# A change to a kernel

A Trainium2 kernel in Tile for eight cores. Each change is traced through the code before it is run; then its result is given, and at the end why.

## The inputs

From the reference program:

~~~python
kernel_name = 'mk_adj_resnorm_d1_adj_r2_8c29f2'
_drawn_inputs = setup_float32
def setup_float32(seed: int=0):
    np.random.seed(seed)
    _w = jnp.asarray
    def _rec_inputs():
        import jax
        import jax.numpy as jnp
        _gk = jax.random.key(0)
        x = -0.000929 + 1 * jax.random.normal(jax.random.fold_in(_gk, 1), (1354, 128), jnp.float32)
        _a = jax.random.bernoulli(jax.random.fold_in(_gk, 2), 0.00295421, (1354, 1354))
        _af = _a.astype(jnp.float32)
        adj = _af
        return (x, adj)
    x, adj = _rec_inputs()
    def _L0_gnn_setup():
        import jax, jax.numpy as jnp
        import numpy as np
        N = 4096
        F_IN = 128
        FILTERS = 128
        EDGE_PROB = 0.004
        key = jax.random.key(0)
        k_x, k_a, k_w1, k_w2, k_w3 = jax.random.split(key, 5)
        x = jax.random.normal(k_x, (N, F_IN), dtype=jnp.float32)
        A = (jax.random.uniform(k_a, (N, N)) < EDGE_PROB).astype(jnp.float32)
        scale = 1.0 / np.sqrt(F_IN)
        W1 = jax.random.normal(k_w1, (F_IN, FILTERS), dtype=jnp.float32) * scale
        W2 = jax.random.normal(k_w2, (F_IN, FILTERS), dtype=jnp.float32) * scale
        W3 = jax.random.normal(k_w3, (F_IN, FILTERS), dtype=jnp.float32) * scale
        return {'x': x, 'A': A, 'W1': W1, 'W2': W2, 'W3': W3}
    _L0_gnn_all = _L0_gnn_setup()
    _L0_gnn_in = {k: v for k, v in _L0_gnn_all.items() if k in ('W1', 'W2', 'W3')}
    del _L0_gnn_all
    return {'x': x, 'adj': adj, 'L0_gnn_W1': _L0_gnn_in['W1'], 'L0_gnn_W2': _L0_gnn_in['W2'], 'L0_gnn_W3': _L0_gnn_in['W3']}
def setup_float32(seed=0):
    import zlib
    import numpy as np
    out = dict(_drawn_inputs(seed))
    spreads = {}
    factors = {}
    for name, (base, spread) in spreads.items():
        noise = np.random.default_rng([zlib.crc32(name.encode()), seed]).standard_normal(out[name].shape)
        drawn = base * np.exp(spread * noise) if base else spread * noise
        out[name] = jnp.asarray(drawn.astype(out[name].dtype))
    for name, factor in factors.items():
        out[name] = (out[name] * factor).astype(out[name].dtype)
    return out
def setup_inputs():
    return {k: jnp.asarray(v).astype(jnp.bfloat16) for k, v in setup_float32(0).items()}
~~~

## The kernel

This version passes the check below.

~~~python
import concourse.bass as bass
from concourse import mybir
N, F, C = 1354, 128, 8
J = (6, 5)
Q = (15, 16)
R = (Q[0] * J[0], Q[1] * J[1])
START = (0, N - C * R[1])
K = (START[1] // J[0], C * Q[1])
OFF = (0, 128)
W = 256
H = (0, 64, F)
BF = mybir.dt.bfloat16
FP = mybir.dt.float32
PSUM = bass.MemoryType.PSUM
GROUPS = [list(range(C))]
LOCAL = 13
def input_shard_spec():
    return {}
def kernel(tc, ins, outs):
    nc = tc.nc
    x, adj = ins["x"], ins["adj"]
    w = [ins["L0_gnn_W%d" % i] for i in (1, 2, 3)]
    out = outs[0]
    ACT = mybir.ActivationFunctionType
    ALU = mybir.AluOpType
    EN = mybir.EngineType
    AX = mybir.AxisListType
    def rows(src, c):
        return src[START[c]:START[c] + C * R[c], :]
    with (
        tc.sbuf_pool(name="sb", bufs=1) as sb,
        tc.tile_pool(name="pa", bufs=1, space=PSUM) as pa,
    ):
        wz = sb.tile([128, 512], BF, name="wz")
        ar = [sb.tile([R[t], N], BF, name="ar%d" % t) for t in range(2)]
        xs = [sb.tile([C * Q[c], J[c], F], BF, name="xs%d" % c) for c in range(2)]
        sel = [sb.tile([C * Q[c], Q[c]], BF, name="sel%d" % c) for c in range(2)]
        wt = [sb.tile([F, F], BF, name="w%d" % i) for i in range(3)]
        wc = [sb.tile([F, F], BF, name="wc%d" % i) for i in range(3)]
        at = [sb.tile([128, J[c], W], BF, name="at%d" % c) for c in range(2)]
        xt = [sb.tile([F, 128], BF, name="xt%d" % t) for t in range(2)]
        yp = [[sb.tile([R[t], H[h + 1] - H[h]], BF, name="yp%d_%d" % (t, h)) for h in range(2)] for t in range(2)]
        gp = [[sb.tile([C * Q[t], J[t], H[h + 1] - H[h]], BF, name="gp%d_%d" % (t, h)) for h in range(2)]
              for t in range(2)]
        gat = [[[sb.tile([C * Q[t], J[t], H[h + 1] - H[h]], BF, name="g%d_%d_%d" % (s, t, h)) for h in range(2)]
                for t in range(2)] for s in range(2)]
        y = [[[sb.tile([R[t], H[h + 1] - H[h]], BF, name="y%d_%d_%d" % (s, t, h)) for h in range(2)]
              for t in range(2)] for s in range(2)]
        yo = [sb.tile([R[t], F], BF, name="yo%d" % t) for t in range(2)]
        go = [sb.tile([C * Q[t], J[t], F], BF, name="go%d" % t) for t in range(2)]
        def tiles(src, c):
            return rows(src, c).rearrange("(m k) f -> m k f", k=J[c])
        nc.scalar.dma_start(out=xs[0][:], in_=tiles(x, 0))
        nc.scalar.dma_start(out=xs[1][:], in_=tiles(x, 1))
        nc.scalar.dma_start(out=wt[2][:], in_=w[2][:, :])
        pid = nc.sync.partition_id()
        base = [nc.s_assert_within(pid * R[t], 0, (C - 1) * R[t]) for t in range(2)]
        def own(src, t):
            return rows(src, t)[bass.ds(base[t], R[t]), :]
        cut = 128 * J[0]
        nc.sync.dma_start(out=ar[0][:, 0:cut], in_=own(adj, 0)[:, 0:cut])
        nc.sync.dma_start(out=ar[0][:, cut:N], in_=own(adj, 0)[:, cut:N])
        nc.sync.dma_start(out=ar[1][:], in_=own(adj, 1))
        ident = sb.tile([128, 128], BF, name="ident")
        nc.gpsimd.memset(ident[:], 0.0)
        masked = nc.gpsimd.affine_select(
            out=ident[:], in_=ident[:], compare_op=ALU.not_equal, fill=1.0, base=0,
            pattern=[[-1, 128]], channel_multiplier=1)
        pads = []
        for t in range(2):
            for u in range(2):
                pads.append(nc.gpsimd.memset(at[t][:, :, OFF[u] + R[u] - R[u] % 2:OFF[u] + 128], 0.0))
            pads.append(nc.gpsimd.memset(xt[t][:, R[t] - R[t] % 2:128], 0.0))
        w2_load = nc.gpsimd.dma_start(out=wt[1][:], in_=w[1][:, :])
        w1_load = nc.gpsimd.dma_start(out=wt[0][:], in_=w[0][:, :])
        chain = [masked] + pads + [w2_load, w1_load]
        for sooner, later in zip(chain, chain[1:]):
            tc.add_manual_dep(later.ins, sooner.ins.name, mybir.DependencyInfo(
                mybir.DependencyClass.NoSync, mybir.DependencyReason.SCHED_ONLY), reason="needed in this order")
        ws = [sb.tile([F, 1], FP, name="ws%d" % i) for i in range(3)]
        def minus_mean(i):
            wj = sb.tile([F, F], BF, name="wj%d" % i)
            nc.vector.tensor_scalar(wj[:], wt[i][:], -1.0 / F, None, op0=ALU.mult, op1=ALU.add, accum_out=ws[i][:])
        def center(i):
            nc.vector.tensor_scalar(wc[i][:], wt[i][:], ws[i][:], 1.0 / 3, op0=ALU.add, op1=ALU.mult)
        pwarm = pa.tile([128, 512], FP, name="f")
        def warm(n, width=128):
            for _ in range(n):
                nc.tensor.matmul(pwarm[:, 0:width], wz[:, 0:128], wz[:, 0:width], start=True, stop=True)
        shared = [gp[t][h][:] for h in range(2) for t in range(2)] + [gat[s][t][h][:] for s in range(2) for t in range(2) for h in range(2)] + [go[t][:] for t in range(2)]
        with (
            tc.manual_schedule(engines={EN.PE, EN.DVE, EN.Activation}),
            tc.collective(replica_groups=GROUPS, sems=len(shared), shared_outs=shared) as cc,
        ):
            def bcast(sem, dst, src, pattern, held=None, **sizes):
                inc = cc.remote_dma_broadcast_einops(
                    dst, src, remote_sem=cc.sems[sem], local_sem=cc.sems[LOCAL], repeat=pattern, sizes=sizes)
                sources.append(src)
                earlier, trigger = trigger_of.get(0), cc.last_trigger
                trigger_of[0] = trigger
                if earlier is not None:
                    tc.add_manual_dep(trigger.ins, earlier.ins.name, mybir.DependencyInfo(
                        mybir.DependencyClass.NoSync, mybir.DependencyReason.SCHED_ONLY), reason="pieces leave in this order")
                if held is not None:
                    held.append((inc, dst, trigger))
                    if len(held) < 2:
                        return trigger
                    wait = cc.wait_inc(cc.sems[sem], sum(i for i, _, _ in held), acquire=[d for _, d, _ in held])
                    for _, _, e in held:
                        tc.declare_no_dep(wait.ins, e.ins, reason="the arrival count covers the own rows")
                    return trigger
                wait = cc.wait_inc(cc.sems[sem], inc, acquire=[dst])
                tc.declare_no_dep(wait.ins, trigger.ins, reason="the arrival count covers the own rows")
                if sem >= 11:
                    tc.add_manual_dep(wait.ins, trigger.ins.name, mybir.DependencyInfo(
                        mybir.DependencyClass.NoSync, mybir.DependencyReason.SCHED_ONLY), reason="the send comes first")
                return trigger
            sent = {}
            trigger_of = {}
            sources = []
            def arrived(reader, key):
                tc.declare_no_dep(reader.ins, sent[key].ins, reason="the arrival count covers the own rows")
            def send(s, t, h):
                sent[s, t, h] = bcast(3 + 4 * s + 2 * t + h, gat[s][t][h][:], y[s][t][h][:],
                      "R (q k) f -> S (R q) k f", k=J[t])
            def columns(t, c, k):
                k0 = START[c] + k
                return ar[t][:, k0:k0 + 127 * J[c] + 1:J[c]]
            def turn(t, c, k0, k1, p, copy, between=()):
                n = R[t]
                for k in range(k0, k1):
                    nc.tensor.transpose(p[:, k - k0, 0:n], columns(t, c, k), ident[:n, :n])
                    for step in between:
                        step()
                    between = ()
                copy(at[c][:, k0:k1, OFF[t]:OFF[t] + n], p[:, 0:k1 - k0, 0:n])
            def bank(name):
                return pa.tile([128, 6, 128], BF, name=name)
            def own_features(t):
                p = pa.tile([128, J[t], Q[t]], FP, name="bc"[t])
                for k in range(J[t]):
                    nc.tensor.matmul(p[:, k, :], xs[t][:, k, :], sel[t][:], start=True, stop=True)
                copy = nc.vector.tensor_copy if t else nc.scalar.copy
                copy(xt[t][:, 0:R[t]].rearrange("f (q k) -> f k q", k=J[t]), p[:])
            held = []
            def share(t, h):
                sent["p", t, h] = bcast((t, 2)[h], gp[t][h][:], yp[t][h][:], "R (q k) f -> S (R q) k f",
                                        held=held if h else None, k=J[t])
            def third(t):
                p = pa.tile([128, F], FP, name="de"[t])
                if t == 0:
                    nc.tensor.matmul(p[:], xt[t][:], wt[2][:], start=True, stop=False)
                    nc.tensor.matmul(p[:], xt[t][:], low[:].to_broadcast([F, F]), start=False, stop=True)
                    for h in range(2):
                        nc.scalar.activation(yp[t][h][:], p[0:R[t], H[h]:H[h + 1]], ACT.Copy, scale=1.0 / 3)
                    share(0, 0)
                    return
                nc.tensor.matmul(p[:], xt[t][:], wc[2][:], start=True, stop=True)
                nc.scalar.copy(yp[t][0][:], p[0:R[t], H[0]:H[1]])
                share(1, 0)
                share(0, 1)
                def rest():
                    nc.vector.tensor_copy(yp[t][1][:], p[0:R[t], H[1]:H[2]])
                    share(1, 1)
                return rest
            def product(s, p, order, done, open_groups):
                for c, h, t, *ks in order:
                    f = slice(H[h], H[h + 1])
                    if c == 3:
                        nc.tensor.matmul(p(t, h), xt[t][:], wc[1][:, f], start=False, stop=False)
                        continue
                    for k in range(*(ks or (J[c],))):
                        if s == 0:
                            g, key = gp[c][h][0:K[c], k, :], ("p", c, h)
                        else:
                            g, key = gat[s - 1][c][h][0:K[c], k, :], (s - 1, c, h)
                        mm = nc.tensor.matmul(p(t, h), at[c][0:K[c], k, OFF[t]:OFF[t] + 128], g,
                                              start=not open_groups and c == 0 and k == 0,
                                              stop=(c == 1 and (s < 2 or h == 1) and k == J[c] - 1))
                        arrived(mm, key)
                    if c == 1 and k == J[c] - 1:
                        done(t, h)
            def piece(s, p):
                def leave(t, h):
                    nc.scalar.copy(y[s][t][h][:], p[h][t][0:R[t], :])
                    send(s, t, h)
                return leave
            nc.vector.memset(wz[:], 0.0)
            vid = nc.vector.partition_id()
            junk = sb.tile([128, 1], FP, name="junk")
            nc.vector.memset(junk[:], 1.0)
            nc.scalar.activation(junk[:], junk[:], ACT.Abs_reciprocal_sqrt)
            for c in range(2):
                first = nc.s_assert_within(vid * Q[c], 0, (C - 1) * Q[c])
                nc.vector.tensor_copy(sel[c][:], ident[0:C * Q[c], bass.ds(first, Q[c])])
            level = sb.tile([128, 128], BF, name="level")
            nc.vector.tensor_scalar(level[:], ident[:], -1.0 / F, None, op0=ALU.add)
            low = sb.tile([F, 1], BF, name="low")
            least = sb.tile([F, F], BF, name="least")
            nc.vector.tensor_scalar(least[:], wt[2][:], -1.0 / F, None, op0=ALU.mult, op1=ALU.add, accum_out=low[:])
            warm(5, 512)
            own_features(0)
            warm(1, 512)
            nc.vector.tensor_copy(ws[2][:], low[:])
            own_features(1)
            center(2)
            third(0)
            pf = [pa.tile([128, F], FP, name="gh"[t]) for t in range(2)]
            def residual(t):
                nc.tensor.matmul(pf[t][:], xt[t][:], level[:], start=True, stop=False)
            dve, act = nc.vector.tensor_copy, nc.scalar.copy
            turn(0, 0, 0, 3, bank("a"), dve)
            later = []
            turn(0, 0, 3, 6, bank("b"), act, between=[lambda: later.append(third(1))])
            later[0]()
            turn(0, 1, 0, 3, bank("c"), act)
            minus_mean(1)
            turn(0, 1, 3, 5, bank("f"), dve)
            for h in range(2):
                f = slice(H[h], H[h + 1])
                after = nc.gpsimd.tensor_scalar(wc[1][:, f], wt[1][:, f], ws[1][:], 1.0 / 3, op0=ALU.add, op1=ALU.mult)
                tc.add_manual_dep(after.ins, trigger_of[0].ins.name, mybir.DependencyInfo(
                    mybir.DependencyClass.NoSync, mybir.DependencyReason.SCHED_ONLY), reason="pieces leave in this order")
                trigger_of[0] = after
            turn(1, 0, 0, 3, bank("d"), dve)
            turn(1, 0, 3, 6, bank("e"), act)
            turn(1, 1, 0, 3, bank("a"), dve)
            turn(1, 1, 3, 5, bank("b"), act)
            minus_mean(0)
            center(0)
            p1 = [[pa.tile([128, H[h + 1] - H[h]], FP, name=n) for n in names] for h, names in enumerate(("cd", "fe"))]
            product(0, lambda t, h: p1[h][t][:],
                    [(0, 0, 0), (1, 0, 0, 0, 4), (3, 0, 0), (1, 0, 0, 4, 5), (0, 0, 1), (3, 0, 1), (1, 0, 1),
                     (0, 1, 0), (3, 1, 0), (1, 1, 0), (0, 1, 1), (3, 1, 1), (1, 1, 1)], piece(0, p1), False)
            p2 = [[pa.tile([128, H[h + 1] - H[h]], FP, name=n) for n in names] for h, names in enumerate(("ab", "cd"))]
            for h in range(2):
                for t in range(2):
                    nc.tensor.matmul(p2[h][t][:], xt[t][:], wc[0][:, H[h]:H[h + 1]],
                                     start=True, stop=False)
            product(1, lambda t, h: p2[h][t][:],
                    [(0, 0, 0), (0, 0, 1, 0, 5), (1, 0, 0), (0, 0, 1, 5, 6), (1, 0, 1),
                     (0, 1, 0), (0, 1, 1, 0, 4), (1, 1, 0), (0, 1, 1, 4, 6), (1, 1, 1)], piece(1, p2), True)
            residual(0)
            residual(1)
            def finish(t, h):
                if h == 0:
                    return
                n = R[t]
                sq = sb.tile([n, F], BF, name="sq%d" % t)
                ss = sb.tile([n, 1], FP, name="ss%d" % t)
                nc.scalar.activation(sq[:], pf[t][0:n, :], ACT.Square, scale=F ** -0.5, accum_out=ss[:])
                nc.scalar.activation(ss[:], ss[:], ACT.Abs_reciprocal_sqrt, bias=1e-5)
                nc.vector.tensor_tensor(yo[t][0:n, :], pf[t][0:n, :], ss[:].to_broadcast([n, F]), op=ALU.mult)
                sent[t] = bcast(11 + t, go[t][:], yo[t][:], "R (q k) f -> S (R q) k f", k=J[t])
            product(2, lambda t, h: pf[t][:, H[h]:H[h + 1]],
                    [(0, 0, 0), (0, 0, 1), (1, 0, 1), (1, 0, 0, 0, 4),
                     (0, 1, 1), (1, 0, 0, 4, 5), (1, 1, 1), (0, 1, 0), (1, 1, 0)], finish, True)
            cc.wait_inc(cc.sems[LOCAL], len(sources) * nc.gpsimd.remote_dma_broadcast_local_sem_inc,
                        acquire_for_writing=sources, block_collective=True)
        for c in (1, 0):
            dst = out[START[c]:START[c] + K[c] * J[c], :].rearrange("(m k) f -> m k f", k=J[c])
            store = nc.sync.dma_start(out=dst, in_=go[c][0:K[c]])
            tc.declare_no_dep(store.ins, sent[c].ins, reason="the arrival count covers the own rows")
            tc.add_manual_dep(store.ins, sent[c].ins.name, mybir.DependencyInfo(
                mybir.DependencyClass.NoSync, mybir.DependencyReason.SCHED_ONLY), reason="the send comes first")
~~~

## The check

Each version is built for the chip and then run in the instruction-level simulator with its race detector on. The run must end, and the outputs must be finite and agree with the reference within bounds. A version can fail by a data race, a semaphore race, a deadlock, NaN or inf, wrong values, a read of memory that it has not written, or a refusal by the build. The simulator fills memory that was never written with NaN and refuses most reads of bytes that still belong to an earlier tile. Tile gives a tile its slot at its first write; tiles of one tag take their slots in the order in which the code first writes them, while other ready work may be reordered; a deadlock over slots is found when the kernel is built.

## Change 1, to the kernel above

~~~diff
--- before.py
+++ after.py
@@ -83,7 +83,11 @@
             nc.vector.tensor_scalar(wj[:], wt[i][:], -1.0 / F, None, op0=ALU.mult, op1=ALU.add, accum_out=ws[i][:])
         def center(i):
             nc.vector.tensor_scalar(wc[i][:], wt[i][:], ws[i][:], 1.0 / 3, op0=ALU.add, op1=ALU.mult)
-        pwarm = pa.tile([128, 512], FP, name="f")
+        counts = {}
+        def psum(shape, dtype, place):
+            counts[place] = counts.get(place, -1) + 1
+            return pa.tile(shape, dtype, name="%s%d" % (place, counts[place]), offset=2048 * "abcdefgh".index(place))
+        pwarm = psum([128, 512], FP, "f")
         def warm(n, width=128):
             for _ in range(n):
                 nc.tensor.matmul(pwarm[:, 0:width], wz[:, 0:128], wz[:, 0:width], start=True, stop=True)
@@ -116,6 +120,7 @@
                         mybir.DependencyClass.NoSync, mybir.DependencyReason.SCHED_ONLY), reason="the send comes first")
                 return trigger
             sent = {}
+            early = []
             trigger_of = {}
             sources = []
             def arrived(reader, key):
@@ -135,9 +140,9 @@
                     between = ()
                 copy(at[c][:, k0:k1, OFF[t]:OFF[t] + n], p[:, 0:k1 - k0, 0:n])
             def bank(name):
-                return pa.tile([128, 6, 128], BF, name=name)
+                return psum([128, 6, 128], BF, name)
             def own_features(t):
-                p = pa.tile([128, J[t], Q[t]], FP, name="bc"[t])
+                p = psum([128, J[t], Q[t]], FP, "bc"[t])
                 for k in range(J[t]):
                     nc.tensor.matmul(p[:, k, :], xs[t][:, k, :], sel[t][:], start=True, stop=True)
                 copy = nc.vector.tensor_copy if t else nc.scalar.copy
@@ -147,7 +152,7 @@
                 sent["p", t, h] = bcast((t, 2)[h], gp[t][h][:], yp[t][h][:], "R (q k) f -> S (R q) k f",
                                         held=held if h else None, k=J[t])
             def third(t):
-                p = pa.tile([128, F], FP, name="de"[t])
+                p = psum([128, F], FP, "de"[t])
                 if t == 0:
                     nc.tensor.matmul(p[:], xt[t][:], wt[2][:], start=True, stop=False)
                     nc.tensor.matmul(p[:], xt[t][:], low[:].to_broadcast([F, F]), start=False, stop=True)
@@ -176,8 +181,10 @@
                             g, key = gat[s - 1][c][h][0:K[c], k, :], (s - 1, c, h)
                         mm = nc.tensor.matmul(p(t, h), at[c][0:K[c], k, OFF[t]:OFF[t] + 128], g,
                                               start=not open_groups and c == 0 and k == 0,
-                                              stop=(c == 1 and (s < 2 or h == 1) and k == J[c] - 1))
+                                              stop=(c == 1 and k == J[c] - 1))
                         arrived(mm, key)
+                        for reader in early:
+                            tc.declare_no_dep(mm.ins, reader.ins, reason="the other half of the features")
                     if c == 1 and k == J[c] - 1:
                         done(t, h)
             def piece(s, p):
@@ -205,9 +212,10 @@
             own_features(1)
             center(2)
             third(0)
-            pf = [pa.tile([128, F], FP, name="gh"[t]) for t in range(2)]
+            pf = [psum([128, 2, 512], FP, "ge"[t]) for t in range(2)]
             def residual(t):
-                nc.tensor.matmul(pf[t][:], xt[t][:], level[:], start=True, stop=False)
+                for h in range(2):
+                    nc.tensor.matmul(pf[t][:, h, 0:H[1]], xt[t][:], level[:, H[h]:H[h + 1]], start=True, stop=False)
             dve, act = nc.vector.tensor_copy, nc.scalar.copy
             turn(0, 0, 0, 3, bank("a"), dve)
             later = []
@@ -228,11 +236,11 @@
             turn(1, 1, 3, 5, bank("b"), act)
             minus_mean(0)
             center(0)
-            p1 = [[pa.tile([128, H[h + 1] - H[h]], FP, name=n) for n in names] for h, names in enumerate(("cd", "fe"))]
+            p1 = [[psum([128, H[h + 1] - H[h]], FP, n) for n in names] for h, names in enumerate(("cd", "fe"))]
             product(0, lambda t, h: p1[h][t][:],
                     [(0, 0, 0), (1, 0, 0, 0, 4), (3, 0, 0), (1, 0, 0, 4, 5), (0, 0, 1), (3, 0, 1), (1, 0, 1),
                      (0, 1, 0), (3, 1, 0), (1, 1, 0), (0, 1, 1), (3, 1, 1), (1, 1, 1)], piece(0, p1), False)
-            p2 = [[pa.tile([128, H[h + 1] - H[h]], FP, name=n) for n in names] for h, names in enumerate(("ab", "cd"))]
+            p2 = [[psum([128, H[h + 1] - H[h]], FP, n) for n in names] for h, names in enumerate(("ab", "cd"))]
             for h in range(2):
                 for t in range(2):
                     nc.tensor.matmul(p2[h][t][:], xt[t][:], wc[0][:, H[h]:H[h + 1]],
@@ -243,18 +251,26 @@
             residual(0)
             residual(1)
             def finish(t, h):
+                n = R[t]
+                sq = sb.tile([n, H[1] + 1], BF, name="sq%d%d" % (t, h))
+                ss = sb.tile([n, 1], FP, name="ss%d%d" % (t, h))
                 if h == 0:
+                    early.append(nc.scalar.activation(sq[:, 0:H[1]], pf[t][0:n, 0, 0:H[1]], ACT.Square, accum_out=ss[:]))
+                    root = sb.tile([n, 1], FP, name="root%d" % t)
+                    after = nc.gpsimd.tensor_scalar(root[:], ss[:], F * 1e-5, 0.5, op0=ALU.add, op1=ALU.pow)
+                    tc.add_manual_dep(after.ins, trigger_of[0].ins.name, mybir.DependencyInfo(
+                        mybir.DependencyClass.NoSync, mybir.DependencyReason.SCHED_ONLY), reason="pieces leave in this order")
+                    trigger_of[0] = after
+                    early.append(nc.vector.tensor_copy(pf[t][0:n, 1, H[1]:H[1] + 1], root[:]))
                     return
-                n = R[t]
-                sq = sb.tile([n, F], BF, name="sq%d" % t)
-                ss = sb.tile([n, 1], FP, name="ss%d" % t)
-                nc.scalar.activation(sq[:], pf[t][0:n, :], ACT.Square, scale=F ** -0.5, accum_out=ss[:])
-                nc.scalar.activation(ss[:], ss[:], ACT.Abs_reciprocal_sqrt, bias=1e-5)
-                nc.vector.tensor_tensor(yo[t][0:n, :], pf[t][0:n, :], ss[:].to_broadcast([n, F]), op=ALU.mult)
+                nc.scalar.activation(sq[:], pf[t][0:n, 1, 0:H[1] + 1], ACT.Square, scale=F ** -0.5, accum_out=ss[:])
+                nc.scalar.activation(ss[:], ss[:], ACT.Abs_reciprocal_sqrt)
+                nc.vector.tensor_tensor(yo[t][0:n, :].rearrange("n (h f) -> n h f", h=2), pf[t][0:n, :, 0:H[1]],
+                                        ss[:].unsqueeze(2).to_broadcast([n, 2, H[1]]), op=ALU.mult)
                 sent[t] = bcast(11 + t, go[t][:], yo[t][:], "R (q k) f -> S (R q) k f", k=J[t])
-            product(2, lambda t, h: pf[t][:, H[h]:H[h + 1]],
-                    [(0, 0, 0), (0, 0, 1), (1, 0, 1), (1, 0, 0, 0, 4),
-                     (0, 1, 1), (1, 0, 0, 4, 5), (1, 1, 1), (0, 1, 0), (1, 1, 0)], finish, True)
+            product(2, lambda t, h: pf[t][:, h, 0:H[1]],
+                    [(0, 0, 0), (0, 0, 1), (1, 0, 1), (1, 0, 0),
+                     (0, 1, 1), (1, 1, 1), (0, 1, 0), (1, 1, 0)], finish, True)
             cc.wait_inc(cc.sems[LOCAL], len(sources) * nc.gpsimd.remote_dma_broadcast_local_sem_inc,
                         acquire_for_writing=sources, block_collective=True)
         for c in (1, 0):
~~~

### Trace

1. The diff, in order.
 - `psum(...)` replaces `pa.tile`. Names become unique ("f0", "e0", …) and each tile gets a fixed byte offset of 2048 × its letter index.
 - `early = []` is added. Each matmul in `product` now calls `tc.declare_no_dep(mm.ins, reader.ins)` for every entry in it.
 - `bank`, `own_features`, `third`, `p1` and `p2` take the same letters as before, through `psum`.
 - The `stop` flag for the last product also closes h = 0.
 - `pf[t]` becomes [128, 2, 512] FP at "g" and "e", and `residual` writes one half per bank.
 - `finish` for h == 0 now does an ACT Square, a Pool pow and a DVE copy into PSUM column 64. For h == 1 it does a 65-wide Square, an rsqrt and one multiply over both halves.
 - The order of `product(2)` no longer splits (1,0,0).

2. Placement. Each `pf` tile takes 2 × 512 × 4 = 4096 bytes. `pf[0]` at 6 × 2048 = 12288 ends at 16384, exactly the eighth bank's end. `pf[1]` at 8192 ends at 12288 and so covers e and f. `bank` tiles are 6 × 128 × 2 = 1536 bytes, under one bank. Everything is within 16 KiB per partition.

3. Does `pf[1]` overlap a live tile in e or f? Tiles there are pwarm and `bank("f")` (f), `third(1)` and `bank("e")` (e), and `p1[1] = ("f", "e")`. A slot is taken at first write, and the first write to `pf[1]` is `residual(1)`, placed after `product(1)` in the PE order. The last readers of `p1[1][t]` are the copies `nc.scalar.copy(y[s][t][h][:], p[h][t][0:R[t], :])` with s = 0, long since issued and needed for `product(1)` inputs of h = 1. No cycle follows. `p2` uses a to d, which does not touch e to h. Counter names are unique too: `pf` makes "e0" and `third(1)` makes "e1".

4. Accumulation bits. `residual` issues `start=True` once per half. Half 0 of `pf[0]` is bank g and half 1 is bank h; for `pf[1]` they are e and f. By the Trainium skill's PSUM page a `first_mm` matmul clears the bits of its own bank only, so neither residual erases the other half's bits. `product(2)` runs with `open_groups=True`, so its matmuls all have start False and add. `stop` now falls at c = 1, k = 4 for both halves, which comes last within each group: (0,0,t) precedes (1,0,t), and (0,1,t) precedes (1,1,t). This closes.

5. Arithmetic of `finish`. At h = 0, `ss` = sum of squares of columns 0–63. Pool gives root = (ss + 128e-5)^0.5. DVE puts root in column 64 of the second half. At h = 1 the Square with scale 128^-0.5 over 65 columns sums (half-1 squares + ss + 128e-5)/128 = mean square + 1e-5. `Abs_reciprocal_sqrt` without bias then matches the removed code's `bias=1e-5`. The values agree when the order holds.

6. Operand legality. `root` and `ss` are SBUF fp32, so Pool touches no PSUM. The DVE copy writes fp32, a 4-byte write into PSUM. The 65-wide Square reads one bank, columns 0–64, all written: 0–63 by TensorE, 64 by DVE. `sq` is 65 wide. The multiply has one PSUM input, [n,2,64] with a 512-element step, and `ss` from SBUF broadcast as [n,2,64]; `yo` viewed as (h f) is [n,2,64]. Shapes match. Whether the builder accepts `pow` on Pool is not shown by the Trainium skill; nothing printed forbids it.

7. Pool order. The new `after` is chained behind `trigger_of[0]`, which is the last s = 1 send, and the later output sends chain behind it. The Pool pow waits on ACT's Square, which waits on (1,0,1)'s matmuls, which wait on s = 1 arrivals. Those arrivals come from triggers ahead of the pow on the queue. No cycle.

8. What does `early` remove? Each h = 0 call appends two instructions: the ACT Square reading `pf[t][0:n, 0, 0:H[1]]`, and the DVE write `early.append(nc.vector.tensor_copy(pf[t][0:n, 1, H[1]:H[1] + 1], root[:]))`. The order of `product(2)`, as (c, h, t), runs: (0,0,0), (0,0,1), (1,0,1) → `finish(1,0)`; (1,0,0) → `finish(0,0)`; then (0,1,1), (1,1,1), (0,1,0), (1,1,0).

9. For the Square: it reads half 0 of `pf[1]`, bank e. Later matmuls into `pf[1]` are (0,1,1) and (1,1,1), at `pf[1][:, 1, 0:64]`, bank f. Different banks, so dropping that edge is sound. For t = 0 the pair is g against h, also sound.

10. For the DVE copy: it writes `pf[1][0:n, 1, 64:65]`, which is bank f. The matmuls of (0,1,1), k = 0 to 5, and of (1,1,1) write bank f columns 0–63, over all 128 partitions. Same bank, same quadrants, two different engines. The stated reason, "the other half of the features", fits the Square but not this write, which lies in the half being accumulated.

11. Is there another path ordering them? The copy comes after `residual(1)` (earlier writes on that bank) and after Square → pow. The matmuls of (0,1,1) need `at[0]`, `ar`-derived data and the arrival of `gat[1][0][1]`; none is produced by that DVE copy. PE waits on remote arrivals and runs on from (1,0,1) through the five matmuls of (1,0,0) into (0,1,1), while the copy waits through three engines. The reverse order is not enforced either: the copy is traced before the matmuls and cannot depend on them. Only `finish(1,1)`'s Square, a reader of both, joins the two.

12. Same for t = 0: the copy into bank h column 64 against (0,1,0) and (1,1,0) in bank h, with the same edge declared away. More matmuls lie between, but they are not a wait.

13. Do disjoint columns save it? The PSUM page says a TensorE write and a VectorE write on one bank × quadrant collide whether or not they touch the same bytes, raise an error, and the VectorE write is mostly dropped; its rule is to guard by bank × quadrant. So the removed edge was a required one. The remaining doubt is whether this run's detector reports by bank or only by byte.

14. Weighing. Space, slots, bits, formula and queue order close. The certain defect is the missing order between the DVE copy into column 64 and the half-1 matmuls, present on every schedule because no semaphore joins them. It would be met before any value comparison. Forecast: a PSUM bank conflict between TensorE and VectorE in bank f, then h, reported as a race.

Verdict before the run: it fails with a data race (chance of passing: 27 in 100).

### Result

The version was refused by the build.

~~~text
AssertionError: tensor_scalar on nc.gpsimd: op0=add and op1=pow must each be one of bypass, add, subtract, mult, max, min, is_equal, is_gt, is_ge, is_le, is_lt, the Pool engine's TENSOR_SCALAR op set (neuron-cc: NCC_IXCG966 "Instruction engine check failed (Pool)"; a bit-vector op pair is a Vector-engine-only form there, NCC_IBIR766). not_equal and the bit-vector ops run on nc.vector.tensor_scalar; divide, pow, mod and abs_max on neither engine's tensor_scalar
~~~

## Trying a fix

The assertion names the Pool call `nc.gpsimd.tensor_scalar(root[:], ss[:], F * 1e-5, 0.5, op0=ALU.add, op1=ALU.pow)`, which the change adds to `finish` for h == 0. `add` is in the Pool's list and `pow` is not; the message bars `pow` on the Vector engine's `tensor_scalar` as well, so moving the call would not cure it. The root exists only so that the later Square of column 64 can square it again. A repair can carry the early sum without a root: `ss * (1 / F) + 1e-5` can be the per-partition `bias` of `Abs_reciprocal_sqrt`, and needs only `mult` and `add`. That also removes the copy into `pf[t][0:n, 1, H[1]:H[1] + 1]`, the unordered VectorE write beside the half-1 matmuls that steps 10 to 13 found. `early` then holds only Squares of the other bank.

~~~diff
--- before.py
+++ after.py
@@ -251,19 +251,16 @@
             residual(0)
             residual(1)
+            roots = {}
             def finish(t, h):
                 n = R[t]
-                sq = sb.tile([n, H[1] + 1], BF, name="sq%d%d" % (t, h))
+                sq = sb.tile([n, H[1]], BF, name="sq%d%d" % (t, h))
                 ss = sb.tile([n, 1], FP, name="ss%d%d" % (t, h))
                 if h == 0:
                     early.append(nc.scalar.activation(sq[:, 0:H[1]], pf[t][0:n, 0, 0:H[1]], ACT.Square, accum_out=ss[:]))
-                    root = sb.tile([n, 1], FP, name="root%d" % t)
-                    after = nc.gpsimd.tensor_scalar(root[:], ss[:], F * 1e-5, 0.5, op0=ALU.add, op1=ALU.pow)
-                    tc.add_manual_dep(after.ins, trigger_of[0].ins.name, mybir.DependencyInfo(
-                        mybir.DependencyClass.NoSync, mybir.DependencyReason.SCHED_ONLY), reason="pieces leave in this order")
-                    trigger_of[0] = after
-                    early.append(nc.vector.tensor_copy(pf[t][0:n, 1, H[1]:H[1] + 1], root[:]))
+                    roots[t] = sb.tile([n, 1], FP, name="root%d" % t)
+                    nc.vector.tensor_scalar(roots[t][:], ss[:], 1.0 / F, 1e-5, op0=ALU.mult, op1=ALU.add)
                     return
-                nc.scalar.activation(sq[:], pf[t][0:n, 1, 0:H[1] + 1], ACT.Square, scale=F ** -0.5, accum_out=ss[:])
-                nc.scalar.activation(ss[:], ss[:], ACT.Abs_reciprocal_sqrt)
+                nc.scalar.activation(sq[:], pf[t][0:n, 1, 0:H[1]], ACT.Square, scale=F ** -0.5, accum_out=ss[:])
+                nc.scalar.activation(ss[:], ss[:], ACT.Abs_reciprocal_sqrt, bias=roots[t][:])
                 nc.vector.tensor_tensor(yo[t][0:n, :].rearrange("n (h f) -> n h f", h=2), pf[t][0:n, :, 0:H[1]],
                                         ss[:].unsqueeze(2).to_broadcast([n, 2, H[1]]), op=ALU.mult)
~~~

No `pow` is left, and no engine but TensorE writes `pf`. The early Square reads bank e or g while later matmuls of that tile write f or h. The scaled half-1 sum plus `ss / F + 1e-5` equals the former mean square plus 1e-5. The new [n, 1] bias comes from SBUF and is ordered by ordinary dependencies. The remaining risks are the two-bank operand of the final multiply and the handling of the `early` declarations, neither reached by the first build. Chance of passing: 82 in 100.

The patched version passed the check.

The run confirms that the build accepts the `mult` and `add` pair and the `bias` operand, and that the patched version passes the check; it was not run on a chip. The patch cures the fault. It gives up the Pool step and the extra PSUM column, but keeps the early half-sum and the single final multiply. No run tested the removal of the PSUM copy alone, so the conflict of steps 10 to 13 stays unproven by a run.

## Why change 1 failed

The rule comes from the build's message: both ops of a `tensor_scalar` on the Pool engine have to be in that engine's set, and power is in neither engine's. Before the change, the kernel took its root with `ACT.Abs_reciprocal_sqrt`, and its Pool `tensor_scalar` on `wc[1]` used only `op0=ALU.add, op1=ALU.mult`, both in the set.

On a chip. The build refuses this version, so no program exists and nothing reaches a chip.

The trace in hindsight. Step 6 went wrong. It reached the right op, "Whether the builder accepts `pow` on Pool is not shown", then closed with "nothing printed forbids it", which treats missing evidence as permission. The printed kernel offered a signal: its only other Pool `tensor_scalar` uses `op0=ALU.add, op1=ALU.mult`, and no instruction there uses `pow`. That did not prove refusal, but it left the new op as an open build risk to rank first.

Step 14 then expected a race report, although a refusal by the build precedes any simulation. Steps 8 to 13 name a second fault: the DVE copy into column 64 of the half being accumulated, with its edge declared away. No run shows it. The patched version has no such write: the early sum stays in SBUF as `roots[t]`, and `early` holds only the Squares, whose bank differs from that of the half-1 matmuls.

To carry over. When a change moves arithmetic to the Pool engine's `tensor_scalar`, check `op0` and `op1` against that engine's allowed list before tracing races. An op used nowhere else in the passing kernel stays an open build risk.
